# A change to a kernel

A Trainium2 kernel in Tile. Each change is traced through the code before it is run; then its result is given, and at the end why.

## The inputs

The reference program's inputs, by name, type and shape:

~~~text
x: float32 [4, 1024, 256]
ctx_1024: float32 [4, 77, 256]
_lenS2: int32 [4]
L0_attn_ln_w: float32 [256]
L0_attn_ln_b: float32 [256]
L0_attn_Wq: float32 [256, 256]
L0_attn_Wk: float32 [256, 256]
L0_attn_Wv: float32 [256, 512]
L0_attn_conv_q: float32 [256, 4]
L0_attn_conv_k: float32 [256, 4]
L0_attn_conv_v: float32 [512, 4]
L0_attn_Wb: float32 [256, 4]
L0_attn_Wa: float32 [256, 4]
L0_attn_A_log: float32 [4]
L0_attn_dt_bias: float32 [4]
L0_attn_Wg: float32 [256, 512]
L0_attn_norm_w: float32 [128]
L0_attn_Wo: float32 [512, 256]
L0_xattn_Wq: float32 [256, 1024]
L0_xattn_Wk: float32 [256, 1024]
L0_xattn_Wv: float32 [256, 1024]
L0_xattn_Wo: float32 [1024, 256]
L0_xattn_q_norm_w: float32 [64]
L0_xattn_k_norm_w: float32 [64]
L0_ffn_router_w: float32 [8, 256]
L0_ffn_gate_w: float32 [8, 256, 512]
L0_ffn_gate_b: float32 [8, 512]
L0_ffn_up_w: float32 [8, 256, 512]
L0_ffn_up_b: float32 [8, 512]
L0_ffn_down_w: float32 [8, 512, 256]
L0_ffn_down_b: float32 [8, 256]
~~~

## The kernel

This version passes the check below. Parts that the changes do not touch are left out, as marked.

~~~python
# ... lines 1 to 4 stand in the diff
from concourse import mybir
from concourse._compat import with_exitstack
F32 = mybir.dt.float32
I32 = mybir.dt.int32
AF = mybir.ActivationFunctionType
ALU = mybir.AluOpType
AX = mybir.AxisListType
PSUM = bass.MemoryType.PSUM
P = 128
B, T, D = 4, 1024, 256
NS = T // P
KC = D // P
H, HK, HV = 4, 64, 128
DV = H * HV
NCH = (2 * D + DV) // P
NQK = 2 * D // P
KCONV = 4
HALO = KCONV - 1
XH, XD, SC = 16, 64, 77
XC = XH * XD // P
# ... lines 25 to 31 stand in the diff
EW = 2 * KC * FF + FC * D
B_G, B_U, B_D = 0, NE * FF, 2 * NE * FF
C_LNW, C_LNB = 0, KC
C_CONV = 2 * KC
C_XQ = C_CONV + NCH * KCONV
C_XK = C_XQ + 1
C_GB = C_XK + 1
C_UB = C_GB + NE * FC
# ... lines 40 to 68 stand in the diff
    narrow[:, N_HEAD : N_HEAD + 2] = k // XD == np.arange(2)
# ... lines 70 to 76 stand in the diff
    nc = tc.nc
    mm = nc.tensor.matmul
    def bc(ap, shape):
        return ap.to_broadcast(shape)
    const = ctx.enter_context(tc.tile_pool(name="const", bufs=1))
    keep = ctx.enter_context(tc.tile_pool(name="keep", bufs=1))
    ps_pool = ctx.enter_context(tc.tile_pool(name="ps", bufs=8, space=PSUM))
    def bank(name):
        return ps_pool.tile([P, 512], F32, tag="bank", name=name)
    sq = const.tile([P, NSQ, P], F32, name="sq")
    nc.sync.dma_start(out=sq, in_=a["consts"])
    nw = const.tile([P, NNARROW], F32, name="nw")
    nc.sync.dma_start(out=nw, in_=a["narrow"])
    cols = const.tile([P, NCOLS], F32, name="cols")
    nc.sync.dma_start(out=cols, in_=a["cols"])
    rows = const.tile([P, NROWS], F32, name="rows")
    nc.sync.dma_start(out=rows, in_=a["rows"])
    ident, le, gt, nge, ones = (sq[:, n, :] for n in (K_ID, K_LE, K_GT, K_NGE, K_ONE))
    rw = const.tile([P, KC, NE], F32, name="rw")
# ... lines 96 to 101 stand in the diff
        nc.sync.dma_start(out=xt, in_=a["x"][:, i * P : (i + 1) * P, :].rearrange("b p d -> p b d"))
        xs.append(xt)
    xg = tc.dram_tile([NROW, D], F32, name="xg")
    yg = tc.dram_tile([NT * P, D], F32, name="yg")
    bd = tc.dram_tile([2 * NE * FC, P], F32, name="bd")
    pbr = bank("pbr")
    nc.tensor.transpose(pbr[0 : 2 * NE * FC, 0:P], cols[:, C_GB:NCOLS], ident)
    br = const.tile([2 * NE * FC, P], F32, name="br")
    nc.vector.tensor_copy(br, pbr[0 : 2 * NE * FC, 0:P])
# ... lines 111 to 119 stand in the diff
    def rsqrt(pool, src, n, eps, scale, name):
        r = pool.tile([P, n], F32, tag=name, name=name, bufs=4)
        nc.vector.tensor_scalar(r, src, scale, eps, ALU.mult, ALU.add)
        nc.gpsimd.tensor_tensor(r, r, nhalf[:, :n], ALU.pow)
        return r
    def layernorm(pool, dst, src, name):
        st = pool.tile([P, 6], F32, tag=f"st{name}", name=f"st{name}", bufs=4)
        mv = pool.tile([P, 2], F32, tag=f"mv{name}", name=f"mv{name}", bufs=4)
        nc.vector.bn_stats(st, src)
        nc.vector.bn_aggr(mv, st)
        r = rsqrt(pool, mv[:, 1:2], 1, EPS, 1.0, f"rs{name}")
        nc.vector.tensor_scalar(dst, src, mv[:, 0:1], r, ALU.subtract, ALU.mult)
    def interleave(*gens):
        gens = list(gens)
        while gens:
            for g in list(gens):
                if next(g, gens) is gens:
                    gens.remove(g)
# ... lines 138 to 144 stand in the diff
    off = 0
    for name, n in (("L0_attn_Wq", D), ("L0_attn_Wk", D), ("L0_attn_Wv", DV)):
        nc.scalar.dma_start(
            out=wqkv[:, :, off : off + n], in_=a[name].rearrange("(c p) n -> p c n", p=P)
        )
        off += n
    nc.scalar.dma_start(out=wba, in_=a["wba"].rearrange("(c p) n -> p c n", p=P))
    wg = wp.tile([P, KC, DV], F32, name="wg")
# ... lines 153 to 170 stand in the diff
            layernorm(slab, n, xs[i][:, b, :], "a")
            nrm.append(n)
        for c in range(KC):
            pt = bank("pt")
            for b in range(B):
                nc.tensor.transpose(
                    pt[:, b * P : (b + 1) * P], nrm[b][:, c * P : (c + 1) * P], ident
# ... lines 178 to 185 stand in the diff
                ALU.add,
            )
        pb = bank("pb")
        pba = pb[:, 0 : B * 2 * H].rearrange("p (b n) -> p b n", b=B)
        for b in range(B):
# ... lines 191 to 197 stand in the diff
                )
        yield
        def small(name):
            return slab.tile([P, B, H], F32, tag=name, name=name)
        beta, za, u, s, s2, p, g = (small(n) for n in ("beta", "za", "u", "s", "s2", "p", "g"))
        nc.scalar.activation(beta, pba[:, :, 0:H], AF.Exp, scale=-1.0)
        nc.vector.tensor_tensor(
            za,
            pba[:, :, H : 2 * H],
            bc(rows[:, R_DT : R_DT + H].unsqueeze(1), [P, B, H]),
            ALU.add,
        )
        nc.vector.tensor_scalar_add(beta, beta, 1.0)
        nc.vector.reciprocal(beta, beta)
        nc.vector.scalar_tensor_tensor(u, za, -1.0, za, ALU.mult, ALU.max)
        nc.scalar.activation(u, u, AF.Exp, scale=-1.0)
        nc.vector.tensor_scalar_add(s, u, 2.0)
        nc.vector.reciprocal(s, s)
# ... lines 216 to 223 left out
        nc.vector.tensor_tensor(g, g, bc(nega.unsqueeze(1), [P, B, H]), ALU.mult)
        nc.vector.tensor_scalar_max(g, g, -1e30)
        pd = bank("pd")
        for n, m in enumerate((le, gt, ones)):
            mm(
                pd[:, n * B * H : (n + 1) * B * H],
                lhsT=m,
                rhs=g.rearrange("p b h -> p (b h)"),
                start=True,
                stop=True,
            )
# ... lines 235 to 463 stand in the diff
            mm(
                po[:, h * HV : (h + 1) * HV],
                lhsT=bp[:, h, 1, :],
                rhs=y[:, h, :],
                start=False,
                stop=h == H - 1,
            )
        pst = bank("pst")
        for h in range(H):
# ... lines 473 to 493 stand in the diff
        osq = work("sqr", [P, H, HV], bufs=3)
# ... lines 495 to 568 stand in the diff
    kbd = xk.tile([P, XC, B, 2 * SC], F32, name="kbd")
    nc.gpsimd.memset(kbd, 0.0)
    vs = xk.tile([SC, B, XH * XD], F32, name="vs")
    ctx_scope = ExitStack()
    cp = ctx_scope.enter_context(tc.tile_pool(name="cp", bufs=2))
    cx = cp.tile([SC, B, D], F32, name="cx", bufs=1)
    nc.sync.dma_start(out=cx, in_=a["ctx_1024"].rearrange("b s d -> s b d"))
    leni = cp.tile([P, B], I32, name="leni", bufs=1)
# ... lines 577 to 580 left out
    nc.vector.tensor_scalar(alive, lens[:SC], nw[:SC, N_PART : N_PART + 1], None, ALU.is_gt)
    bias = xk.tile([P, B, SC], F32, name="bias")
    for b in range(B):
        nc.vector.tensor_scalar(
            bias[:, b, :], nw[:, N_POS : N_POS + SC], lens[:, b : b + 1], -1e9, ALU.is_ge, ALU.mult
        )
    wqk = xk.tile([P, 1], F32, name="wqk")
    nc.vector.tensor_tensor(wqk, cols[:, C_XQ : C_XQ + 1], cols[:, C_XK : C_XK + 1], ALU.mult)
    cT = cp.tile([P, KC, B * SC], F32, name="cT", bufs=1)
    for c in range(KC):
        pt = bank("pc")
        for b in range(B):
            nc.tensor.transpose(
                pt[:, b * SC : (b + 1) * SC], cx[:, b, c * P : (c + 1) * P], ident[:SC, :SC]
            )
        nc.vector.tensor_copy(cT[:, c, :], pt[:, 0 : B * SC])
    def context(b):
        def projected(w, j):
            ps = bank("pkv")
            for kc in range(KC):
                mm(
                    ps[:SC, :],
                    lhsT=cT[:, kc, b * SC : (b + 1) * SC],
                    rhs=w[:, kc, j * 512 : (j + 1) * 512],
                    start=kc == 0,
                    stop=kc == KC - 1,
                )
            return ps[:SC, :]
        for j in range(2):
            pv = projected(xwv, j)
            yield
            nc.scalar.copy(vs[:, b, j * 512 : (j + 1) * 512], pv)
        for j in range(2):
            pk = projected(xwk, j)
            yield
            pk3 = pk.rearrange("p (h d) -> p h d", d=XD)
            ksq = cp.tile([SC, XH // 2, XD], F32, tag="ksq", name="ksq")
            nc.scalar.activation(ksq, pk3, AF.Square)
            ks = cp.tile([SC, XH // 2], F32, tag="ks", name="ks")
            nc.vector.tensor_reduce(ks, ksq, AX.X, ALU.add)
            kr = cp.tile([SC, XH // 2], F32, tag="kr", name="kr")
            nc.vector.tensor_scalar(kr, ks, 1.0 / XD, EPS, ALU.mult, ALU.add)
            nc.gpsimd.tensor_tensor(kr, kr, nhalf[:SC, : XH // 2], ALU.pow)
            nc.gpsimd.tensor_scalar_mul(kr, kr, alive[:, b : b + 1])
            kn = cp.tile([SC, XH // 2, XD], F32, tag="kn", name="kn", bufs=4)
            nc.vector.tensor_tensor(kn, pk3, bc(kr.unsqueeze(2), [SC, XH // 2, XD]), ALU.mult)
            yield
            pt = bank("pkt")
            for c in range(4):
                nc.tensor.transpose(
                    pt[:, c * SC : (c + 1) * SC],
                    kn[:, 2 * c : 2 * c + 2, :].rearrange("p h d -> p (h d)"),
                    ident[:SC, :SC],
                )
            yield
            for q in range(2):
                r = slice(q * XD, (q + 1) * XD)
                nc.vector.tensor_scalar_mul(
                    kbd[r, 4 * j : 4 * j + 4, b, q * SC : (q + 1) * SC],
                    pt[r, 0 : 4 * SC].rearrange("p (c s) -> p c s", s=SC),
                    wqk[r],
                )
    interleave(*(context(b) for b in range(B)))
    ctx_scope.close()
    xkv_scope.close()
    xq = x_scope.enter_context(tc.tile_pool(name="xq", bufs=2))
    def queries(i, t):
        xT = xp.tile([P, KC, B * P], F32, tag="xT", name="xT", bufs=1)
        for c in range(KC):
            pt = bank("pxt")
            for b in range(B):
                nc.tensor.transpose(
                    pt[:, b * P : (b + 1) * P], xs[i][:, b, c * P : (c + 1) * P], ident
                )
            yield
            nc.scalar.copy(xT[:, c, :], pt)
        t["qT"] = qT = xq.tile([P, XC, B * P], F32, tag="qT", name="qT")
        pss = bank("pss")
        for c in range(XC):
            pp = bank("pq")
            for kc in range(KC):
                mm(
                    pp,
                    lhsT=xwq[:, kc, c * P : (c + 1) * P],
                    rhs=xT[:, kc, :],
                    start=kc == 0,
                    stop=kc == KC - 1,
                )
            yield
            nc.scalar.copy(qT[:, c, :], pp)
            qsq = xp.tile([P, B * P], F32, tag="qsq", name="qsq")
            nc.scalar.activation(qsq, pp, AF.Square)
            yield
            for b in range(B):
                mm(
                    pss[:, b * XH + 2 * c : b * XH + 2 * c + 2],
                    lhsT=qsq[:, b * P : (b + 1) * P],
                    rhs=nw[:, N_HEAD : N_HEAD + 2],
# ... lines 679 to 681 left out
        ss = xp.tile([P, B, XH], F32, tag="qss", name="qss")
        nc.vector.tensor_copy(ss.rearrange("p b h -> p (b h)"), pss[:, 0 : B * XH])
        t["ss"] = ss
    def attend(i, b, t):
        rq = rsqrt(xp, t["ss"][:, b, :], XH, XD * EPS, 1.0, "rq")
        sc = xq.tile([P, XH, SC], F32, tag="sc", name="sc", bufs=4)
        for c0, n in ((0, 3), (3, 3), (6, 2)):
            ps = bank("psc")
            for c in range(c0, c0 + n):
                mm(
# ... lines 692 to 697 left out
            yield
            nc.vector.tensor_tensor(
                sc[:, 2 * c0 : 2 * (c0 + n), :],
                ps[:, 0 : n * 2 * SC].rearrange("p (h s) -> p h s", s=SC),
                bc(rq[:, 2 * c0 : 2 * (c0 + n)].unsqueeze(2), [P, 2 * n, SC]),
                ALU.mult,
            )
        nc.gpsimd.tensor_tensor(sc, sc, bc(bias[:, b : b + 1, :], [P, XH, SC]), ALU.add)
        yield
        top = xp.tile([P, XH], F32, tag="top", name="top", bufs=4)
        nc.vector.tensor_reduce(top, sc, AX.X, ALU.max)
        nc.vector.tensor_tensor(sc, sc, bc(top.unsqueeze(2), [P, XH, SC]), ALU.subtract)
        nc.scalar.activation(sc, sc, AF.Exp)
        yield
        den = xp.tile([P, XH], F32, tag="den", name="den", bufs=4)
        nc.vector.tensor_reduce(den, sc, AX.X, ALU.add)
        nc.vector.reciprocal(den, den)
        nc.gpsimd.tensor_tensor(sc, sc, bc(den.unsqueeze(2), [P, XH, SC]), ALU.mult)
        yield
        oT = xp.tile([P, XC, P], F32, tag="oT", name="oT", bufs=4)
        for g in range(4):
            pt = bank("pat")
            for h in range(4):
                nc.tensor.transpose(pt[:SC, h * P : (h + 1) * P], sc[:, 4 * g + h, :], ident)
            yield
            aT = xp.tile([SC, 4, P], F32, tag="aT", name="aT", bufs=3)
            if g % 2:
                nc.scalar.copy(aT.rearrange("p h t -> p (h t)"), pt[:SC, :])
            else:
                nc.vector.tensor_copy(aT.rearrange("p h t -> p (h t)"), pt[:SC, :])
            po = bank("pav")
            for h in range(4):
                r = slice((h % 2) * XD, (h % 2 + 1) * XD)
                mm(
                    po[r, (h // 2) * P : (h // 2 + 1) * P],
                    lhsT=vs[:, b, (4 * g + h) * XD : (4 * g + h + 1) * XD],
# ... lines 734 to 737 left out
            yield
            nc.scalar.copy(oT[:, 2 * g : 2 * g + 2, :].rearrange("p c t -> p (c t)"), po[:, 0 : 2 * P])
        px = bank("pxo")
        for c in range(XC):
            mm(px[:, 0:D], lhsT=oT[:, c, :], rhs=xwo[:, c, :], start=c == 0, stop=c == XC - 1)
        yield
        x2 = xp.tile([P, D], F32, tag="x2", name="x2")
        nc.vector.tensor_tensor(x2, xs[i][:, b, :], px[:, 0:D], ALU.add)
        layernorm(xp, xs[i][:, b, :], x2, "c")
    t = [{} for _ in range(NS)]
    interleave(queries(0, t[0]))
    for i in range(NS):
        ahead = [queries(i + 1, t[i + 1])] if i + 1 < NS else []
        interleave(*ahead, *(attend(i, b, t[i]) for b in range(B)))
    x_scope.close()
    xw_scope.close()
    ek = ctx.enter_context(tc.tile_pool(name="ek", bufs=1))
    r_scope = ExitStack()
    rp = r_scope.enter_context(tc.tile_pool(name="rp", bufs=1, side="right"))
    wall = ek.tile([P, NE * EW], F32, name="wall")
    for e in range(NE):
        for off, n, w in ((0, "gate_w", FF), (KC * FF, "up_w", FF), (2 * KC * FF, "down_w", D)):
# ... lines 760 to 764 left out
    ball = ek.tile([P, B_D + NE * D], F32, name="ball")
    nc.scalar.dma_start(out=ball[:, 0:B_D].rearrange("p (n c) -> p n c", c=P), in_=bc(bd.rearrange("(o n) c -> o n c", o=1), [P, 2 * NE * FC, P]))
    nc.scalar.dma_start(out=ball[:, B_D:], in_=bc(a["L0_ffn_down_b"].rearrange("(o e) d -> o (e d)", o=1), [P, NE * D]))
    def tiles():
        def t(name, shape, dt=F32):
            return rp.tile(shape, dt, name=name)
        full = t("full", [P, NE, T * B // P])
        nt, upto = t("nt", [P, NE]), t("upto", [P, NE])
        steps = nw[:, N_STEP : N_STEP + T * B // P].unsqueeze(1)
        count = t("count", [P, NE])
        nc.vector.tensor_tensor(count, free, nw[:, N_FREE : N_FREE + NE], ALU.subtract)
        nc.vector.tensor_tensor(
            full, bc(count.unsqueeze(2), [P, NE, T * B // P]), bc(steps, [P, NE, T * B // P]), ALU.is_gt
        )
        nc.vector.tensor_reduce(nt, full, AX.X, ALU.add)
        sq8 = t("sq8", [P, NE, NE])
        lt = nw[:, N_LT : N_LT + NE * NE].rearrange("p (e j) -> p e j", e=NE)
        nc.vector.tensor_tensor(sq8, bc(nt.unsqueeze(1), [P, NE, NE]), lt, ALU.mult)
        nc.vector.tensor_reduce(upto, sq8, AX.X, ALU.add)
        nc.vector.tensor_tensor(upto, upto, nt, ALU.add)
        past = t("past", [P, NT, NE])
        number = bc(nw[:, N_STEP : N_STEP + NT].unsqueeze(2), [P, NT, NE])
        nc.vector.scalar_tensor_tensor(
            past, number, 1.0 / P, bc(upto.unsqueeze(1), [P, NT, NE]), ALU.mult, ALU.is_ge
        )
        ex_, row = t("tex", [P, NT]), t("trow", [P, NT])
        nc.vector.tensor_reduce(ex_, past, AX.X, ALU.add)
        nc.vector.tensor_tensor(past, past, bc(nt.unsqueeze(1), [P, NT, NE]), ALU.mult)
        nc.vector.tensor_reduce(row, past, AX.X, ALU.add)
        nc.vector.scalar_tensor_tensor(
            row, row, -1.0 * P, nw[:, N_STEP : N_STEP + NT], ALU.mult, ALU.add
# ... lines 796 to 798 left out
        ei, ri = (ek.tile([P, NT], I32, name=n) for n in ("ei", "ri"))
# ... lines 800 to 816 left out
    at = ek.tile([P, NS, B, 2], F32, name="at")
# ... lines 818 to 820 left out
    def route(i):
        xT = rp.tile([P, KC, B * P], F32, tag="xT", name="xT3")
        for c in range(KC):
            pt = bank("pet")
# ... lines 825 to 829 left out
        pr = bank("pr")
# ... lines 831 to 840 left out
        pw = rp.tile([P, B, NE], F32, tag="pw", name="pw")
# ... lines 842 to 850 left out
        big, same = (rp.tile([P, B, NE, NE], F32, tag=n, name=n) for n in ("big", "same"))
# ... lines 852 to 872 left out
        both = sel[:, 2].rearrange("p b e -> p (b e)")
# ... lines 874 to 915 left out
    ep = ctx.enter_context(tc.tile_pool(name="ep", bufs=2))
    SP, PE, DVE = (mybir.EngineType.SP, mybir.EngineType.PE, mybir.EngineType.DVE)
# ... lines 918 to 926 left out
    def turned(j):
        t = st[j]
        pt = bank("pmx")
# ... lines 930 to 933 left out
    def hidden(j):
# ... lines 935 to 939 left out
        pg, pu = bank("pgt"), bank("pup")
# ... lines 941 to 949 left out
        sg = ep.tile([P, FF], F32, tag="sg", name="sge", bufs=2)
# ... lines 951 to 955 left out
    def turn_h(j):
        t = st[j]
        pt = bank("pmh")
# ... lines 959 to 978 left out
        for step, ahead in ((fetch, 3), (hidden, 0), (turn_h, -1), (turned, 1), (down, -1)):
# ... lines 980 to 1016 left out
def _laid_out(inputs):
# ... lines 1018 to 1021 left out
    cols = np.concatenate(
        [
# ... lines 1024 to 1026 left out
            np.tile(g["L0_xattn_q_norm_w"], P // XD).reshape(P, 1),
            np.tile(g["L0_xattn_k_norm_w"], P // XD).reshape(P, 1),
# ... lines 1029 to 1033 left out
    row = np.concatenate([g["L0_attn_A_log"], g["L0_attn_dt_bias"], g["L0_attn_norm_w"]])
    arrays = {k: g[k] for k in _WHOLE}
    arrays["cols"] = cols
    arrays["rows"] = np.tile(row[None, :], (P, 1))
# ... lines 1038 to 1056 left out
~~~

## The check

Each version is built for the chip and then run in the instruction-level simulator with its race detector on. The run must end, and the outputs must be finite and agree with the reference within bounds. A version can fail by a data race, a semaphore race, a deadlock, NaN or inf, wrong values, a read of memory that it has not written, or a refusal by the build. The simulator fills memory that was never written with NaN and refuses most reads of bytes that still belong to an earlier tile. Tile gives a tile its slot at its first write; tiles of one tag take their slots in the order in which the code first writes them, while other ready work may be reordered; a deadlock over slots is found when the kernel is built.

## Change 1, to the kernel above

~~~diff
--- before.py
+++ after.py
@@ -1,4 +1,5 @@
 from contextlib import ExitStack
+from itertools import chain
 import numpy as np
 import concourse.bass as bass
 import concourse.tile as tile
@@ -25,7 +26,8 @@
 NE, FF = 8, 512
 FC = FF // P
 EPS = 1e-5
-LEVELS = (2, 4, 8, 16, 32, 64)
+Q = 32
+NQ = P // Q
 NT = (2 * B * T + NE * (P - 1)) // P
 STRIDE = B * T
 NROW = NE * STRIDE + NE * P
@@ -40,29 +42,23 @@
 NCOLS = C_UB + NE * FC
 R_ALOG, R_DT, R_NW = 0, H, 2 * H
 NROWS = 2 * H + HV
-K_ID, K_LE, K_GT, K_NGE, K_ONE, K_M1, K_M1T = range(7)
-K_LEV = 7
-NSQ = K_LEV + len(LEVELS)
+K_ID, K_LE, K_GT, K_NGE, K_ONE = range(5)
+NSQ = 5
 N_POS, N_PART, N_HEAD = 0, SC, SC + 1
 N_LT = N_HEAD + 2
 N_FREE = N_LT + NE * NE
 N_STEP = N_FREE + NE
-NNARROW = N_STEP + max(NT, B * T // P)
+N_UNIT = N_STEP + max(NT, B * T // P)
+NNARROW = N_UNIT + Q * Q // 2
 def _consts():
     k = np.arange(P)[:, None]
     c = np.arange(P)[None, :]
-    def level(m):
-        return (k // m == c // m + 1) & ((c // m) % 2 == 0)
     sq = np.zeros((NSQ, P, P), np.float32)
     sq[K_ID] = k == c
     sq[K_LE] = k <= c
     sq[K_GT] = k > c
     sq[K_NGE] = -1.0 * (c >= k)
     sq[K_ONE] = 1.0
-    sq[K_M1] = level(1)
-    sq[K_M1T] = level(1).T
-    for n, m in enumerate(LEVELS):
-        sq[K_LEV + n] = level(m)
     narrow = np.zeros((P, NNARROW), np.float32)
     narrow[:, N_POS : N_POS + SC] = np.arange(SC)
     narrow[:, N_PART] = np.arange(P)
@@ -70,7 +66,10 @@
     e = np.arange(NE)
     narrow[:, N_LT : N_LT + NE * NE] = (e[None, :] < e[:, None]).reshape(-1)
     narrow[:, N_FREE : N_FREE + NE] = e * STRIDE - 1
-    narrow[:, N_STEP:] = np.arange(NNARROW - N_STEP) * P
+    narrow[:, N_STEP:N_UNIT] = np.arange(N_UNIT - N_STEP) * P
+    unit = np.eye(Q, dtype=np.float32).reshape(Q // 2, 2, Q)
+    narrow[: P // 2, N_UNIT:] = unit[:, 0].reshape(-1)
+    narrow[P // 2 :, N_UNIT:] = unit[:, 1].reshape(-1)
     return np.ascontiguousarray(sq.transpose(1, 0, 2)), narrow
 @with_exitstack
 def kernel_body(ctx: ExitStack, tc: tile.TileContext, a: dict, out: bass.AP):
@@ -96,6 +95,8 @@
     nc.scalar.dma_start(out=rw, in_=a["rwT"].rearrange("(c p) e -> p c e", p=P))
     nhalf = const.tile([P, XH], F32, name="nhalf")
     nc.gpsimd.memset(nhalf, -0.5)
+    phalf = const.tile([P, B], F32, name="phalf")
+    nc.gpsimd.memset(phalf, 0.5)
     xs = []
     for i in range(NS):
         xt = keep.tile([P, B, D], F32, tag=f"xs{i}", name=f"xs{i}")
@@ -111,9 +112,16 @@
     nc.sync.dma_start(out=bd, in_=br)
     zero = const.tile([P, 1, D], F32, name="zero")
     nc.gpsimd.memset(zero, 0.0)
+    ab = tc.dram_tile([2 * NQ * B * H, Q * Q], F32, name="ab")
+    ub = tc.dram_tile([2 * B * P, H * P], F32, name="ub")
+    for j in range(2):
+        nc.scalar.dma_start(
+            out=ub[j * B * P : (j + 1) * B * P, :].rearrange("(p r) (c d) -> p (r c) d", p=P, d=D),
+            in_=bc(zero, [P, B * H * P // D, D]),
+        )
     def clear(i):
         n = NROW // NS
-        nc.sync.dma_start(
+        nc.scalar.dma_start(
             out=xg[i * n : (i + 1) * n, :].rearrange("(p r) d -> p r d", p=P),
             in_=bc(zero, [P, n // P, D]),
         )
@@ -138,7 +146,7 @@
     scan_scope, proj_scope = ExitStack(), ExitStack()
     wp = scan_scope.enter_context(tc.tile_pool(name="dw", bufs=1))
     wk = scan_scope.enter_context(tc.tile_pool(name="dwk", bufs=2))
-    slab = scan_scope.enter_context(tc.tile_pool(name="dslab", bufs=3))
+    slab = scan_scope.enter_context(tc.tile_pool(name="dslab", bufs=2))
     pj = proj_scope.enter_context(tc.tile_pool(name="pj", bufs=1, side="right"))
     wqkv = pj.tile([P, KC, NCH * P], F32, name="wqkv")
     wba = pj.tile([P, KC, 2 * H], F32, name="wba")
@@ -153,18 +161,50 @@
     nc.scalar.dma_start(out=wg, in_=a["L0_attn_Wg"].rearrange("(c p) n -> p c n", p=P))
     wo = wp.tile([P, H, D], F32, name="wo")
     nc.scalar.dma_start(out=wo, in_=a["L0_attn_Wo"].rearrange("(h p) n -> p h n", p=P))
+    pnw = bank("pnw")
+    nc.tensor.transpose(pnw[:, 0:P], rows[:, R_NW : R_NW + HV], ident)
+    nwc = wp.tile([P, 1], F32, name="nwc")
+    nc.vector.tensor_scalar_mul(nwc, pnw[:, 0:1], HV**0.5)
+    nc.vector.tensor_scalar_mul(
+        wo.rearrange("p h n -> p (h n)"), wo.rearrange("p h n -> p (h n)"), nwc
+    )
     nega = pj.tile([P, H], F32, name="nega")
     nc.scalar.activation(nega, rows[:, R_ALOG : R_ALOG + H], AF.Exp)
     nc.vector.tensor_scalar(nega, nega, 1e30, -1.0, ALU.min, ALU.mult)
     state = []
     for b in range(B):
-        s = wp.tile([P, 2, 2 * HV], F32, tag=f"state{b}", name=f"state{b}")
+        s = wp.tile([P, 2, HV], F32, tag=f"state{b}", name=f"state{b}")
         nc.gpsimd.memset(s, 0.0)
         state.append(s)
-    halo = pj.tile([P, NCH, B, HALO], F32, name="halo")
-    nc.gpsimd.memset(halo, 0.0)
+    before = []
+    def convolve(dst, c, nT):
+        w0 = C_CONV + c * KCONV
+        for j in range(2):
+            pp = bank("pp")
+            for kc in range(KC):
+                mm(
+                    pp[:, 0 : 2 * (HALO + P)],
+                    lhsT=wqkv[:, kc, c * P : (c + 1) * P],
+                    rhs=nT[:, kc, 2 * j : 2 * j + 2, :].rearrange("p b t -> p (b t)"),
+                    start=kc == 0,
+                    stop=kc == KC - 1,
+                )
+            yield
+            pre = pp[:, 0 : 2 * (HALO + P)].rearrange("p (b t) -> p b t", b=2)
+            ch = dst[:, 2 * j : 2 * j + 2, :]
+            nc.scalar.activation(ch, pre[:, :, 0:P], AF.Identity, scale=cols[:, w0 : w0 + 1])
+            for n in range(1, KCONV):
+                nc.vector.scalar_tensor_tensor(
+                    ch, pre[:, :, n : n + P], cols[:, w0 + n : w0 + n + 1], ch, ALU.mult, ALU.add
+                )
+        nc.scalar.activation(dst, dst, AF.Silu)
     def project(i, made):
-        nT = slab.tile([P, KC, B * P], F32, tag="nT", name="nT")
+        nT = slab.tile([P, KC, B, HALO + P], F32, tag="nT", name="nT")
+        if i:
+            nc.gpsimd.tensor_copy(nT[:, :, :, 0:HALO], before[-1][:, :, :, P:])
+        else:
+            nc.gpsimd.memset(nT[:, :, :, 0:HALO], 0.0)
+        before.append(nT)
         nrm = []
         for b in range(B):
             n = pj.tile([P, D], F32, tag="nrm", name="nrm", bufs=4)
@@ -178,8 +218,8 @@
                 )
             yield
             nc.vector.tensor_scalar(
-                nT[:, c, :],
-                pt,
+                nT[:, c, :, HALO:],
+                pt.rearrange("p (b t) -> p b t", b=B),
                 cols[:, C_LNW + c : C_LNW + c + 1],
                 cols[:, C_LNB + c : C_LNB + c + 1],
                 ALU.mult,
@@ -191,7 +231,7 @@
             for kc in range(KC):
                 mm(
                     pba[:, b, :],
-                    lhsT=nT[:, kc, b * P : (b + 1) * P],
+                    lhsT=nT[:, kc, b, HALO:],
                     rhs=wba[:, kc, :],
                     start=kc == 0,
                     stop=kc == KC - 1,
@@ -235,229 +275,264 @@
         yield
         ex = slab.tile([P, 3, B, H], F32, tag="ex", name="ex")
         nc.scalar.activation(ex.rearrange("p n b h -> p (n b h)"), pd[:, 0 : 3 * B * H], AF.Exp)
-        nb, cw, cd = (small(n) for n in ("nb", "cw", "cd"))
-        nc.vector.tensor_scalar_mul(nb, beta, -1.0)
-        nc.vector.tensor_scalar_mul(cw, ex[:, 0], -1.0)
-        nc.vector.tensor_tensor(cd, ex[:, 1], beta, ALU.mult)
         el = slab.tile([P, B, 2], F32, tag="el", name="el")
         whole = ex[:, 2].rearrange("p b (r q) -> p b r q", q=2)
         for par in range(2):
             h0 = par * HK
             nc.vector.tensor_copy(el[h0 : h0 + HK], whole[h0 : h0 + HK, :, :, par])
-        chans = []
-        for c in range(NCH):
-            pp = bank("pp")
-            for kc in range(KC):
-                mm(
-                    pp,
-                    lhsT=wqkv[:, kc, c * P : (c + 1) * P],
-                    rhs=nT[:, kc, :],
-                    start=kc == 0,
-                    stop=kc == KC - 1,
-                )
-            yield
-            pre = pj.tile([P, B, HALO + P], F32, tag="pre", name="pre", bufs=2)
-            nc.gpsimd.tensor_copy(pre[:, :, 0:HALO], halo[:, c])
-            nc.scalar.copy(pre[:, :, HALO:], pp.rearrange("p (b t) -> p b t", b=B))
-            nc.gpsimd.tensor_copy(halo[:, c], pre[:, :, P : P + HALO])
-            ch = pj.tile([P, B, P], F32, tag=f"ch{c}", name="ch", bufs=2)
-            w0 = C_CONV + c * KCONV
-            nc.vector.tensor_scalar_mul(ch, pre[:, :, 0:P], cols[:, w0 : w0 + 1])
-            for j in range(1, KCONV):
-                nc.vector.scalar_tensor_tensor(
-                    ch, pre[:, :, j : j + P], cols[:, w0 + j : w0 + j + 1], ch, ALU.mult, ALU.add
-                )
-            nc.scalar.activation(ch, ch, AF.Silu)
-            chans.append(ch)
-        made.update(nT=nT, chans=chans, g=g, ex=ex, nb=nb, cw=cw, cd=cd, el=el)
+        qw = slab.tile([P, B, 2, H], F32, tag="qw", name="qw")
+        nc.vector.tensor_copy(qw[:, :, 0, :], ex[:, 0])
+        nc.vector.tensor_scalar_mul(qw[:, :, 1, :], ex[:, 0], -1.0)
+        kq = [slab.tile([P, 2, B, P], F32, tag=f"kq{r}", name="kq") for r in range(2)]
+        pss = bank("pss")
+        for r in range(2):
+            for n in range(2):
+                yield from convolve(kq[r][:, n], (1 - n) * 2 + r, nT)
+                sqr = wk.tile([P, B, P], F32, tag="sqr", name="sqr", bufs=3)
+                nc.scalar.activation(sqr, kq[r][:, n], AF.Square)
+                yield
+                for b in range(B):
+                    o = (n * B + b) * H + 2 * r
+                    mm(
+                        pss[:, o : o + 2],
+                        lhsT=sqr[:, b, :],
+                        rhs=nw[:, N_HEAD : N_HEAD + 2],
+                        start=True,
+                        stop=True,
+                    )
+        yield
+        eq, rk, ik, nb, cd = (small(n) for n in ("eq", "rk", "ik", "nb", "cd"))
+        both = pss[:, 0 : 2 * B * H].rearrange("p (n b h) -> p n b h", n=2, b=B)
+        nc.vector.tensor_scalar(eq, both[:, 1], 1e-6, EPS * HV * HK, ALU.add, ALU.mult)
+        nc.vector.tensor_scalar_add(ik, both[:, 0], 1e-6)
+        nc.vector.reciprocal(rk, ik)
+        nc.gpsimd.tensor_tensor(ik, ik, bc(phalf.unsqueeze(2), [P, B, H]), ALU.pow)
+        nc.vector.scalar_tensor_tensor(nb, beta, -1.0, rk, ALU.mult, ALU.mult)
+        nc.vector.scalar_tensor_tensor(cd, ex[:, 1], -1.0, nb, ALU.mult, ALU.mult)
+        made.update(nT=nT, kq=kq, g=g, nb=nb, cd=cd, ik=ik, eq=eq, el=el, qw=qw)
+    def values(made):
+        made["v"] = v = [slab.tile([P, B, P], F32, tag=f"v{c}", name="v") for c in range(H)]
+        for c in range(H):
+            yield from convolve(v[c], NQK + c, made["nT"])
     def work(name, shape, **kw):
         return wk.tile(shape, F32, tag=name, name=name, **kw)
-    def scale(dst, src, by, n):
-        nc.gpsimd.tensor_tensor(dst, src, bc(by.unsqueeze(2), [P, H, n]), ALU.mult)
-    def prepare(b, made, t):
-        g, ex, chans = made["g"], made["ex"], made["chans"]
-        pt = bank("ptok")
-        for c in range(NQK):
-            nc.tensor.transpose(pt[:, c * P : (c + 1) * P], chans[c][:, b, :], ident)
+    def prepare(i, b, made, t):
+        g, kq = made["g"], made["kq"]
         ee = work("ee", [P, H, 2, P])
         nc.gpsimd.tensor_tensor(
             ee[:, :, 1, :], bc(le.unsqueeze(1), [P, H, P]), bc(g[:, b, :].unsqueeze(2), [P, H, P]), ALU.mult
         )
         yield
-        pt3 = pt.rearrange("p (h d) -> p h d", d=HK)
-        sqr = work("sqr", [P, 2 * H, HK], bufs=3)
-        nc.scalar.activation(sqr, pt3, AF.Square)
-        ss = slab.tile([P, 2 * H], F32, tag="ss", name="ss", bufs=4)
-        nc.vector.tensor_reduce(ss, sqr, AX.X, ALU.add)
-        rr = rsqrt(slab, ss, 2 * H, 1e-6, 1.0, "rr")
-        nc.gpsimd.tensor_scalar_mul(rr[:, 0:H], rr[:, 0:H], HK**-0.5)
         pe = bank("pe")
         mm(pe, lhsT=gt, rhs=ee[:, :, 1, :], start=True, stop=True)
         nc.scalar.activation(ee[:, :, 0, :], pe.rearrange("p (h t) -> p h t", h=H), AF.Exp)
-        scale(ee[:, :, 0, :], ee[:, :, 0, :], made["nb"][:, b, :], P)
         nc.gpsimd.tensor_tensor(
             ee[:, :, 1, :], ee[:, :, 0, :], bc(nge.unsqueeze(1), [P, H, P]), ALU.mult
         )
         yield
-        qk = work("qk", [P, 2 * H, HK])
-        nc.vector.tensor_tensor(qk, pt3, bc(rr.unsqueeze(2), [P, 2 * H, HK]), ALU.mult)
-        t["kw"], t["kd"] = work("kw", [P, H, HK], bufs=4), work("kd", [P, H, HK], bufs=4)
-        qd = work("qd", [P, H, HK], bufs=3)
-        scale(qd, qk[:, :H], ex[:, 0, b, :], HK)
-        scale(t["kw"], qk[:, H:], made["cw"][:, b, :], HK)
-        scale(t["kd"], qk[:, H:], made["cd"][:, b, :], HK)
+        t["bp"] = bp = work("bp", [P, H, 2, P], bufs=6)
+        for par in range(2):
+            h0 = slice(par * HK, (par + 1) * HK)
+            pk = bank("pk")
+            for r in range(2):
+                mm(
+                    pk[:, r * 2 * P : (r + 1) * 2 * P],
+                    lhsT=kq[r][h0, 0, b, :],
+                    rhs=kq[r][h0, :, b, :],
+                    start=True,
+                    stop=True,
+                )
+            yield
+            for r in range(2):
+                h = 2 * r + par
+                nc.vector.scalar_tensor_tensor(
+                    bp[:, h],
+                    pk[:, r * 2 * P : (r + 1) * 2 * P].rearrange("p (n t) -> p n t", n=2),
+                    made["nb"][:, b, h : h + 1],
+                    ee[:, h],
+                    ALU.mult,
+                    ALU.mult,
+                )
+        for j in range(NQ):
+            r0 = ((i % 2) * NQ + j) * B * H + b * H
+            nc.sync.dma_start(
+                out=ab[r0 : r0 + H, :].rearrange("h (s t) -> s h t", s=Q),
+                in_=bp[j * Q : (j + 1) * Q, :, 0, j * Q : (j + 1) * Q],
+            )
+    def blocks(i, parts):
+        n = NQ * B * H
+        am = slab.tile([P, Q, Q], F32, tag="am", name="am", bufs=1)
+        for half in range(2):
+            nc.sync.dma_start(
+                out=am[half * n : (half + 1) * n].rearrange("p s t -> p (s t)"),
+                in_=ab[(i % 2) * n : (i % 2 + 1) * n, :],
+            )
+        ut = slab.tile([P, Q // 2, Q], F32, tag="ut", name="ut", bufs=1)
+        pr = slab.tile([P, Q // 2, Q], F32, tag="pr", name="pr", bufs=1)
+        nc.gpsimd.tensor_copy(ut.rearrange("p r t -> p (r t)"), nw[:, N_UNIT:])
+        yield
+        for k in range(Q - 1):
+            r, w = k // 2 + 1, Q - 1 - k
+            nc.vector.tensor_tensor(
+                pr[:, :r, :w],
+                bc(ut[:, :r, k : k + 1], [P, r, w]),
+                bc(am[:, k : k + 1, k + 1 :], [P, r, w]),
+                ALU.mult,
+            )
+            nc.vector.tensor_tensor(
+                ut[:, :r, k + 1 :], ut[:, :r, k + 1 :], pr[:, :r, :w], ALU.add
+            )
+            if k % 4 == 3:
+                yield
+        base = (i % 2) * B * P
+        whole = ub[base : base + B * P, :].rearrange(
+            "(b j r q) (h c) -> q j b h r c", b=B, j=NQ, q=2, h=H
+        )
+        for j in range(NQ):
+            for half in range(2):
+                p0 = half * n + j * B * H
+                for b in range(B):
+                    nc.sync.dma_start(
+                        out=whole[half, j, b, :, :, j * Q : (j + 1) * Q],
+                        in_=ut[p0 + b * H : p0 + (b + 1) * H],
+                    )
+        for b in range(B):
+            parts[b]["tt"] = tt = work("tt", [P, H, P], bufs=5)
+            nc.sync.dma_start(
+                out=tt.rearrange("p h t -> p (h t)"), in_=ub[base + b * P : base + (b + 1) * P, :]
+            )
+    def invert(t):
+        bp, tt = t["bp"], t["tt"]
+        pw = bank("pw")
+        for h in range(H):
+            nc.tensor.transpose(pw[:, h * P : (h + 1) * P], tt[:, h, :], ident)
+        yield
+        tr = work("tr", [P, H, P])
+        nc.scalar.copy(tr.rearrange("p h t -> p (h t)"), pw)
+        lo, hi = slice(0, Q), slice(Q, 2 * Q)
+        early, late = (slice(0, Q), slice(2 * Q, 3 * Q)), (slice(Q, 2 * Q), slice(3 * Q, P))
+        pl = bank("pl")
+        for h in range(H):
+            for e, l in zip(early, late):
+                mm(
+                    pl[l, h * Q : (h + 1) * Q],
+                    lhsT=bp[e, h, 0, l],
+                    rhs=tr[e, h, e],
+                    start=True,
+                    stop=True,
+                )
+        yield
+        p1 = work("p1", [P, H, P], bufs=3)
+        for n, l in enumerate(late):
+            (nc.scalar.copy if n else nc.vector.tensor_copy)(
+                p1[l, :, 0:Q], pl[l, 0 : H * Q].rearrange("p (h t) -> p h t", h=H)
+            )
+        pu = bank("pu")
+        for h in range(H):
+            for e, l in zip(early, late):
+                mm(
+                    pu[e, h * Q : (h + 1) * Q],
+                    lhsT=p1[l, h, 0:Q],
+                    rhs=tt[l, h, l],
+                    start=True,
+                    stop=True,
+                )
+            mm(pu[hi, h * Q : (h + 1) * Q], lhsT=tt[hi, h, hi], rhs=p1[hi, h, 0:Q], start=True, stop=True)
+        yield
+        pu3 = pu[:, 0 : H * Q].rearrange("p (h t) -> p h t", h=H)
+        nc.vector.tensor_copy(tr[hi, :, lo], pu3[hi])
+        for n, (e, l) in enumerate(zip(early, late)):
+            (nc.vector.tensor_copy if n else nc.scalar.copy)(tt[e, :, l], pu3[e])
+        e, l = slice(0, P // 2), slice(P // 2, P)
+        pl = bank("pl")
+        for h in range(H):
+            mm(pl[l, h * HK : (h + 1) * HK], lhsT=bp[e, h, 0, l], rhs=tr[e, h, e], start=True, stop=True)
+        yield
+        nc.vector.tensor_copy(p1[l, :, 0:HK], pl[l, 0 : H * HK].rearrange("p (h t) -> p h t", h=H))
+        pu = bank("pu")
+        for h in range(H):
+            mm(pu[e, h * HK : (h + 1) * HK], lhsT=p1[l, h, 0:HK], rhs=tt[l, h, l], start=True, stop=True)
+        yield
+        nc.vector.tensor_copy(tt[e, :, l], pu[e, 0 : H * HK].rearrange("p (h t) -> p h t", h=H))
+    def scan(i, b, made, t):
+        tt, bp, nT, kq = t["tt"], t["bp"], made["nT"], made["kq"]
+        pt = bank("ptok")
+        for n in range(2):
+            for r in range(2):
+                c = 2 * n + r
+                nc.tensor.transpose(pt[:, c * P : (c + 1) * P], kq[r][:, 1 - n, b, :], ident)
         pv = bank("pv")
         for c in range(H):
-            nc.tensor.transpose(pv[:, c * P : (c + 1) * P], chans[NQK + c][:, b, :], ident)
-        yield
-        t["vt"] = work("vt", [P, H, HV], bufs=4)
-        nc.scalar.copy(t["vt"].rearrange("p h v -> p (h v)"), pv)
-        pq = bank("pq")
-        for r in range(2):
-            for n, h0 in enumerate((H, 0)):
-                nc.tensor.transpose(
-                    pq[:, (2 * r + n) * P : (2 * r + n + 1) * P],
-                    qk[:, h0 + 2 * r : h0 + 2 * r + 2, :].rearrange("p h d -> p (h d)"),
-                    ident,
-                )
-        yield
-        kqT = work("kqT", [P, 2, 2, P])
-        nc.scalar.copy(kqT.rearrange("p r n t -> p (r n t)"), pq)
+            nc.tensor.transpose(pv[:, c * P : (c + 1) * P], made["v"][c][:, b, :], ident)
+        yield
+        qk = work("qk", [P, 2 * H, HK])
+        nc.vector.tensor_tensor(
+            qk,
+            pt.rearrange("p (h d) -> p h d", d=HK),
+            bc(made["qw"][:, b].rearrange("p n h -> p (n h)").unsqueeze(2), [P, 2 * H, HK]),
+            ALU.mult,
+        )
+        kd, vt = work("kd", [P, H, HK]), work("vt", [P, H, HV])
+        for h in range(H):
+            nc.scalar.activation(
+                kd[:, h], pt[:, (H + h) * HK : (H + h + 1) * HK], AF.Identity,
+                scale=made["cd"][:, b, h : h + 1],
+            )
+            nc.scalar.activation(
+                vt[:, h], pv[:, h * HV : (h + 1) * HV], AF.Identity,
+                scale=made["ik"][:, b, h : h + 1],
+            )
         pqd = bank("pqd")
         for r in range(2):
             nc.tensor.transpose(
                 pqd[:, r * P : (r + 1) * P],
-                qd[:, 2 * r : 2 * r + 2, :].rearrange("p h d -> p (h d)"),
+                qk[:, 2 * r : 2 * r + 2, :].rearrange("p h d -> p (h d)"),
                 ident,
             )
-        yield
-        t["qdT"] = work("qdT", [P, 2, P], bufs=4)
-        nc.scalar.copy(t["qdT"].rearrange("p r t -> p (r t)"), pqd[:, 0 : 2 * P])
-        t["bp"] = bp = work("bp", [P, H, 2, P], bufs=4)
-        for par in range(2):
-            h0 = par * HK
-            pk = bank("pk")
-            for r in range(2):
-                mm(
-                    pk[:, r * 2 * P : (r + 1) * 2 * P],
-                    lhsT=kqT[h0 : h0 + HK, r, 0, :],
-                    rhs=kqT[h0 : h0 + HK, r, :, :].rearrange("p n t -> p (n t)"),
-                    start=True,
-                    stop=True,
-                )
-            yield
-            nc.vector.tensor_tensor(
-                bp.rearrange("p (r q) n t -> p r q (n t)", q=2)[:, :, par, :],
-                pk.rearrange("p (r x) -> p r x", r=2),
-                ee.rearrange("p (r q) n t -> p r q (n t)", q=2)[:, :, par, :],
-                ALU.mult,
-            )
-    def invert(t):
-        bp = t["bp"]
-        pw = bank("pw")
-        for h in range(H):
-            nc.tensor.transpose(pw[:, h * P : (h + 1) * P], bp[:, h, 0, :], ident)
-        tr = work("tr", [P, H, P], bufs=4)
-        t["tt"] = tt = work("tt", [P, H, P], bufs=4)
-        ib = bc(ident.unsqueeze(1), [P, H, P])
-        m1, m1t = (bc(sq[:, n, :].unsqueeze(1), [P, H, P]) for n in (K_M1, K_M1T))
-        nc.gpsimd.tensor_tensor(tt, bp[:, :, 0, :], m1t, ALU.mult)
-        nc.gpsimd.tensor_tensor(tt, tt, ib, ALU.add)
-        yield
-        nc.vector.tensor_tensor(tr, pw.rearrange("p (h t) -> p h t", h=H), m1, ALU.mult)
-        nc.vector.tensor_tensor(tr, tr, ib, ALU.add)
-        for n, m in enumerate(LEVELS):
-            def half(x, k, m=m):
-                return x.rearrange("p h (j k m) -> p h j k m", k=2, m=m)[:, :, :, k, :]
-            pl = bank("pl")
-            for h in range(H):
-                mm(
-                    pl[:, h * HK : (h + 1) * HK],
-                    lhsT=bp[:, h, 0, :],
-                    rhs=half(tr, 0)[:, h],
-                    start=True,
-                    stop=True,
-                )
-            p1 = work("p1", [P, H, P], bufs=4)
-            nc.gpsimd.memset(half(p1, 1), 0.0)
-            yield
-            mask = half(sq[:, K_LEV + n : K_LEV + n + 1, :], 0)
-            nc.vector.tensor_tensor(
-                half(p1, 0),
-                pl[:, 0 : H * HK].rearrange("p (h j m) -> p h j m", h=H, m=m),
-                bc(mask, [P, H, HK // m, m]),
-                ALU.mult,
-            )
-            pu = bank("pu")
-            for h in range(H):
-                if m < P // 2:
-                    mm(
-                        pu[:, h * HK : (h + 1) * HK],
-                        lhsT=tt[:, h, :],
-                        rhs=half(p1, 0)[:, h],
-                        start=True,
-                        stop=True,
-                    )
-                mm(
-                    pu[:, (H + h) * HK : (H + h + 1) * HK],
-                    lhsT=p1[:, h, :],
-                    rhs=half(tt, 1)[:, h],
-                    start=True,
-                    stop=True,
-                )
-            yield
-            for k, x in ((0, tr), (1, tt)):
-                if k == 1 or m < P // 2:
-                    nc.vector.tensor_tensor(
-                        half(x, k),
-                        half(x, k),
-                        pu[:, k * H * HK : (k + 1) * H * HK].rearrange(
-                            "p (h j m) -> p h j m", h=H, m=m
-                        ),
-                        ALU.add,
-                    )
-    def scan(i, b, made, t):
-        tt, bp, nT = t["tt"], t["bp"], made["nT"]
         pwt = bank("pwt")
         for h in range(H):
             h0 = (h % 2) * HK
             mm(
                 pwt[h0 : h0 + HK, (h // 2) * P : (h // 2 + 1) * P],
-                lhsT=t["kw"][:, h, :],
+                lhsT=qk[:, H + h, :],
                 rhs=tt[:, h, :],
                 start=True,
                 stop=True,
             )
         yield
-        wt = work("qd", [P, 2, P], bufs=3)
+        qdT = work("qdT", [P, 2, P])
+        nc.scalar.copy(qdT.rearrange("p r t -> p (r t)"), pqd[:, 0 : 2 * P])
+        wt = work("wt", [P, 2, P])
         nc.scalar.copy(wt.rearrange("p r t -> p (r t)"), pwt[:, 0 : 2 * P])
         py = bank("py")
         for h in range(H):
             mm(
                 py[:, h * HV : (h + 1) * HV],
                 lhsT=tt[:, h, :],
-                rhs=t["vt"][:, h, :],
+                rhs=vt[:, h, :],
                 start=h == 0,
                 stop=False,
             )
-        for r in range(2):
+        for h in range(H):
+            h0 = slice((h % 2) * HK, (h % 2 + 1) * HK)
             mm(
-                py[:, r * 2 * HV : (r + 1) * 2 * HV],
-                lhsT=wt[:, r, :],
-                rhs=state[b][:, r, :],
+                py[:, h * HV : (h + 1) * HV],
+                lhsT=wt[h0, h // 2, :],
+                rhs=state[b][h0, h // 2, :],
                 start=False,
-                stop=r == 1,
-            )
-        yield
-        y = work("p1", [P, H, HV], bufs=4)
+                stop=h == H - 1,
+            )
+        yield
+        y = work("y", [P, H, HV])
         nc.vector.tensor_copy(y.rearrange("p h v -> p (h v)"), py)
         po = bank("po")
-        for r in range(2):
+        for h in range(H):
+            h0 = slice((h % 2) * HK, (h % 2 + 1) * HK)
             mm(
-                po[:, r * 2 * HV : (r + 1) * 2 * HV],
-                lhsT=t["qdT"][:, r, :],
-                rhs=state[b][:, r, :],
-                start=r == 0,
+                po[:, h * HV : (h + 1) * HV],
+                lhsT=qdT[h0, h // 2, :],
+                rhs=state[b][h0, h // 2, :],
+                start=h == 0,
                 stop=False,
             )
         for h in range(H):
@@ -473,21 +548,15 @@
             h0 = (h % 2) * HK
             mm(
                 pst[h0 : h0 + HK, (h // 2) * HV : (h // 2 + 1) * HV],
-                lhsT=t["kd"][:, h, :],
+                lhsT=kd[:, h, :],
                 rhs=y[:, h, :],
                 start=True,
                 stop=True,
             )
-        for h in range(H):
-            r, q = h // 2, h % 2
-            s = state[b][q * HK : (q + 1) * HK, r, q * HV : (q + 1) * HV]
+        for r in range(2):
+            s = state[b][:, r, :]
             nc.vector.scalar_tensor_tensor(
-                s,
-                s,
-                made["el"][q * HK : (q + 1) * HK, b, r : r + 1],
-                pst[q * HK : (q + 1) * HK, r * HV : (r + 1) * HV],
-                ALU.mult,
-                ALU.add,
+                s, s, made["el"][:, b, r : r + 1], pst[:, r * HV : (r + 1) * HV], ALU.mult, ALU.add
             )
         yield
         po3 = po.rearrange("p (h v) -> p h v", h=H)
@@ -495,74 +564,76 @@
         nc.scalar.activation(osq, po3, AF.Square)
         so = slab.tile([P, H], F32, tag="so", name="so", bufs=4)
         nc.vector.tensor_reduce(so, osq, AX.X, ALU.add)
-        ro = rsqrt(slab, so, H, EPS, 1.0 / HV, "ro")
+        nc.vector.tensor_tensor(so, so, made["eq"][:, b, :], ALU.add)
+        nc.gpsimd.tensor_tensor(so, so, nhalf[:, :H], ALU.pow)
         yield
         pg = bank("pg")
         for kc in range(KC):
             mm(
                 pg,
-                lhsT=nT[:, kc, b * P : (b + 1) * P],
+                lhsT=nT[:, kc, b, HALO:],
                 rhs=wg[:, kc, :],
                 start=kc == 0,
                 stop=kc == KC - 1,
             )
         sg = work("sqr", [P, H, HV], bufs=3)
         nc.scalar.activation(sg, pg.rearrange("p (h v) -> p h v", h=H), AF.Silu)
-        nc.gpsimd.tensor_tensor(
-            sg, sg, bc(rows[:, R_NW : R_NW + HV].unsqueeze(1), [P, H, HV]), ALU.mult
-        )
-        og = work("tr", [P, H, HV], bufs=4)
-        nc.vector.tensor_tensor(og, po3, bc(ro.unsqueeze(2), [P, H, HV]), ALU.mult)
+        og = work("og", [P, H, HV])
+        nc.vector.tensor_tensor(og, po3, bc(so.unsqueeze(2), [P, H, HV]), ALU.mult)
         nc.gpsimd.tensor_tensor(og, og, sg, ALU.mult)
         yield
         pot = bank("pot")
         for h in range(H):
             nc.tensor.transpose(pot[:, h * P : (h + 1) * P], og[:, h, :], ident)
         yield
-        ot = work("tt", [P, H, P], bufs=4)
+        ot = work("ot", [P, H, P])
         nc.scalar.copy(ot.rearrange("p h t -> p (h t)"), pot)
         px = bank("px")
         for h in range(H):
             mm(px[:, 0:D], lhsT=ot[:, h, :], rhs=wo[:, h, :], start=h == 0, stop=h == H - 1)
         yield
-        x1 = work("qd", [P, D], bufs=3)
+        x1 = work("x1", [P, D], bufs=1)
         nc.vector.scalar_tensor_tensor(x1, xs[i][:, b, :], 2.0, px[:, 0:D], ALU.mult, ALU.add)
         layernorm(slab, xs[i][:, b, :], x1, "b")
     made = [{} for _ in range(NS)]
     parts = [[{} for _ in range(B)] for _ in range(NS)]
-    def ready(i, b):
-        while "chans" not in made[i]:
-            yield
-        yield from prepare(b, made[i], parts[i][b])
-    def turn(i, b):
-        if i >= 0:
-            yield from scan(i, b, made[i], parts[i][b])
-        if i + 1 < NS:
-            yield from ready(i + 1, b)
+    def scans(i, *batches):
+        return [scan(i, b, made[i], parts[i][b]) for b in batches]
+    def prepared(i):
+        gens = [prepare(i, b, made[i], parts[i][b]) for b in range(B)]
+        return [chain(*gens[n::2]) for n in range(2)]
+    def inverted(i):
+        gens = [invert(parts[i][b]) for b in range(B)]
+        return [chain(*gens[n::2]) for n in range(2)]
     interleave(project(0, made[0]))
-    interleave(*(ready(0, b) for b in (0, 1)))
+    interleave(*prepared(0))
+    interleave(blocks(0, parts[0]), values(made[0]))
     for i in range(NS):
         clear(i)
-        ahead = [project(i + 1, made[i + 1])] if i + 1 < NS else []
-        interleave(*(invert(parts[i][b]) for b in (0, 1)), *(turn(i - 1, b) for b in (2, 3)), *ahead)
         if i + 1 == NS:
             break
-        interleave(*(invert(parts[i][b]) for b in (2, 3)), *(turn(i, b) for b in (0, 1)))
+        n = i + 1
+        interleave(*inverted(i), project(n, made[n]))
+        interleave(*prepared(n), *scans(i, 0, 1))
+        interleave(blocks(n, parts[n]), *scans(i, 2, 3), values(made[n]))
     proj_scope.close()
     xw_scope, xkv_scope = ExitStack(), ExitStack()
-    xw = xw_scope.enter_context(tc.tile_pool(name="xw", bufs=1, side="right"))
     xkv = xkv_scope.enter_context(tc.tile_pool(name="xkv", bufs=1, side="right"))
+    xwk = xkv.tile([P, KC, XH * XD], F32, name="xwk")
+    xwv = xkv.tile([P, KC, XH * XD], F32, name="xwv")
+    def xload(w, n):
+        nc.sync.dma_start(out=w, in_=a[f"L0_xattn_{n}"].rearrange("(c p) n -> p c n", p=P))
+    xload(xwk, "Wk")
+    xload(xwv, "Wv")
+    interleave(*inverted(i))
+    interleave(*scans(i, 0, 1))
+    interleave(*scans(i, 2, 3))
+    scan_scope.close()
+    xw = xw_scope.enter_context(tc.tile_pool(name="xw", bufs=1))
     xwq = xw.tile([P, KC, XH * XD], F32, name="xwq")
     xwo = xw.tile([P, XC, D], F32, name="xwo")
-    xwk = xkv.tile([P, KC, XH * XD], F32, name="xwk")
-    xwv = xkv.tile([P, KC, XH * XD], F32, name="xwv")
-    for w, n in ((xwk, "Wk"), (xwv, "Wv"), (xwq, "Wq"), (xwo, "Wo")):
-        nc.sync.dma_start(
-            out=w, in_=a[f"L0_xattn_{n}"].rearrange("(c p) n -> p c n", p=P)
-        )
-    interleave(*(invert(parts[i][b]) for b in (2, 3)), *(turn(i, b) for b in (0, 1)))
-    interleave(*(turn(i, b) for b in (2, 3)))
-    scan_scope.close()
+    xload(xwq, "Wq")
+    xload(xwo, "Wo")
     x_scope = ExitStack()
     xk = x_scope.enter_context(tc.tile_pool(name="xk", bufs=1))
     xp = x_scope.enter_context(tc.tile_pool(name="xp", bufs=2))
~~~

### Trace

1. The hunks, in order.
- `chain` import; `LEVELS` gives way to `Q = 32`, `NQ = 4`; level masks leave `sq`; `nw` gains 512 unit columns.
- `phalf` [P, B]; DRAM `ab` [128, 1024] and `ub` [1024, 512], `ub` zero-filled; `clear` moves to the ACT queue.
- `dslab` bufs 3 to 2; bank `pnw` scales `wo`; `state` becomes [P, 2, HV].
- `convolve` reads `pp` directly; `nT` carries the halo through `before`.
- `project` builds `kq`, `pss`, `eq`, `ik`, `nb`, `cd`, `qw`; `values` builds `v`.
- `prepare` stores diagonal blocks to `ab`; `blocks` inverts them and returns them through `ub`; `invert` merges them.
- `scan`: per-head matmuls into `py` and `po` on partition slices `h0`; new tags.
- New interleave order; the `xw` pool opens later.

2. DRAM staging. The zero fill has B·P = 512 rows, so r = 4, c = 2 and (r c) = 8, equal to `B * H * P // D` = 8. In `ab`, `r0 = ((i % 2) * NQ + j) * B * H + b * H` reaches 7·16 + 12 = 124, plus 4 rows gives 128. `n` = 64, so both halves of `am` load rows written by `prepare(i, ·)` in the preceding interleave. In `ub`, row = b·128 + j·32 + 2r + q; the source partitions `half * n + j * 16 + b * 4` match the `ab` row order. The off-diagonal blocks of `ub` keep the zeros, since the later fills land in SBUF `tt`.

3. Recurrence in `blocks`. Half q holds rows 2r + q of the unit matrix. At k = 0, r = 1 covers rows 0 and 1; at k = 30, r = 16 and w = 1. Row s has a nonzero entry in column k only for s ≤ k, which r = k//2 + 1 covers. Only `am[:, k, k+1:]`, the strict upper part, is read. `pr[:, :r, :w]` is written before the add reads it. Both SBUF inputs start at partition 0.

4. Halo. i = 0 memsets columns 0:3; later trips copy `before[-1][:, :, :, P:]`, columns 128:131, before the append. `nT` has 2 slots. `nT(i+1)` is written in the first interleave of trip i and needs `nT(i-1)`, last read by `scans(i-1, 2, 3)` in the previous trip. `pp[:, 0:262]` fits a bank of 512. The taps read one PSUM tensor and one SBUF tensor, which is legal.

5. Slots. `bp` has 6: allocations 0–3 for i = 0, then 4–7 in `prepared(1)`. Numbers 6 and 7 need `bp(0, b=0)` and `bp(0, b=1)`, released by `scans(0, 0, 1)` of the same interleave, which use no tile of `prepare`. `tt` has 5: `tt(n, 0)` takes the spare, the next two follow scans 0 and 1, and the last waits for scan 2, which runs alongside and does not depend on `blocks(n)`. `v` and `kq` hold trips i and i+1 in 2 slots. For banks, `pss` stays live through four convolutions beside one `pp` and two inverts of one or two banks each, under 8.

6. `invert`, row tiles. `pl[l, ...]` takes `lhsT=bp[e, h, 0, l]` with e = 0:32 writing partitions 32:64 and e = 64:96 writing 96:128. These are different row tiles, but different quadrants of the bank. In `pu`, l = 32:64 writes 0:32, l = 96:128 writes 64:96, and `tt[hi, h, hi]` (rows 32:64) writes 32:64. Each quadrant sees one row tile. The reads `p1[l, h, 0:Q]` and `p1[hi, h, 0:Q]` lie in the parts copied; `tr[0:64, h, 0:64]` comes from the full copy of `pw` plus `tr[hi, :, lo]`. The final level writes from one row tile per bank.

7. `pk` in `prepare`. `lhsT=kq[r][h0, 0, b, :]` uses rows 0:64 for par = 0 and 64:128 for par = 1, and `pk = bank("pk")` sits inside the `par` loop, so each row tile has a bank of its own. That line closes it.

8. `py` in `scan`. Do two row tiles share this bank? The old lines used `lhsT=wt[:, r, :]`, all 128 rows. The new loop gives:
- h = 0: `wt[0:64, 0]`, `state[0:64, 0]`, out `py[:, 0:128]`
- h = 1: `wt[64:128, 0]`, `state[64:128, 0]`, out `py[:, 128:256]`
- h = 2: rows 0:64, out `py[:, 256:384]`
- h = 3: rows 64:128, out `py[:, 384:512]`

The stationary operand has 128 columns, so each matmul writes all four quadrants of one bank. The row tile follows the operands' start partition, so it alternates between 0 and 64 on consecutive instructions. The Trainium skill, page "TensorE: Matmul & The Clock Gate", states that matmuls in distinct row groups run concurrently, starting about 4 ns apart. The Trainium skill, page "PSUM — Partial Sum Buffer", states that different row tiles cannot access one bank at the same time, that software has to synchronise them, and that two such writes of one tiling mode into one bank and quadrant raise the collision error, at 4 or more fp32 columns per matmul. Tile gives two TensorE instructions queue order only. The h = 0 and h = 1 matmuls write disjoint columns, and neither reads anything the other makes; as two TensorE instructions they get no wait between them. No `yield` separates them either. The writes are unordered on one bank and quadrant, first in `scans(0, 0, 1)`.

9. `po` in `scan` has the same form: `lhsT=qdT[h0, h // 2, :]` into `po[:, h * HV : (h + 1) * HV]`, rows 0:64 and 64:128 in turn, one bank. It is a second conflict a few instructions later. The flags alone are sound: `start=h == 0` clears the bank's bits on all quadrants, h = 1..3 overwrite their own columns, and the `bp` matmuls accumulate.

10. Remaining places. `pwt` and `pst` use full-row operands and differ only in output partitions. The `state` update reads `pst[:, r*HV:(r+1)*HV]`, whose two halves are written by h = 2r and 2r+1; `el` is written for both parities. `nwc` takes column 0 of the transposed norm row, one weight per value channel, matching the partitions of `wo`. `eq` = (|q|² + 1e-6)·EPS·HV·HK with the factor √HV in `nwc` reproduces the output norm for unnormalised q. The SBUF total cannot be formed, because several pool contents are left out; a refusal for space remains possible.

11. Weighing. No printed line gives a build refusal or a slot cycle, though space is unsummed. The staging, halo and inversion accesses close. The back-to-back matmuls from row tiles 0 and 64 into `py`, and then into `po`, occur in every `scan`, with nothing ordering them. The forecast is a PSUM bank conflict at the state matmuls into `py` in the first scan.

Verdict before the run: it fails with a data race (chance of passing: 10 in 100).

### Result

The version failed with a data race.

~~~text
PsumBankConflict: PSUM bank conflict (core 0): PE WRITE(py_1075) and the earlier PE WRITE(py_1075) both use PSUM bank 3, partitions 0-31, and nothing orders them: the earlier instruction is PE instruction #307 and engine PE is only synchronized with PE instructions through #298. PSUM collision: two Tensor Engine matmuls from different row tiles (stationary operands at SBUF partitions 0 and 64, tiling mode 64x128) write the same PSUM bank quadrant (partitions 0-127 and 0-127) without ordering. The PE array runs different row tiles of one tiling mode concurrently; on trn2 this is NRT error 1004 (PSUM_COLLISION) at 4 or more fp32 columns per matmul and silently wrong sums at 1-2 columns.
Prior Instruction I-1080 :  PE Matmult wait:S[Activation_49]>=87 out=[dt.float32@py_1075_set:[[512, 128], [1, 128]]] in=[dt.float32@state0_140_set:[[256, 64], [1, 128]], dt.float32@wt_1073_set:[[256, 64], [1, 128]]] start_tensor_calc=False stop_tensor_calc=False tile_size=(64, 128) tile_position=(0, 0) 
Current Instruction I-1081 :  PE Matmult out=[dt.float32@py_1075_set+128:[[512, 128], [1, 128]]] in=[dt.float32@state0_140_set+16384:[[256, 64], [1, 128]], dt.float32@wt_1073_set+16384:[[256, 64], [1, 128]]] start_tensor_calc=False stop_tensor_calc=False tile_size=(64, 128) tile_position=(64, 0) 
~~~

## Trying a fix

Step 8 found this: `py_1075` in bank 3 takes PE instruction #307 from `state0_140` rows 0, then I-1081 from row 64, with PE synchronized only through #298. Step 9's `po` repeats it. Each parity needs its own bank in both places; `state` can stay compact.

~~~diff
--- before.py
+++ after.py
@@ -505,11 +505,11 @@
         wt = work("wt", [P, 2, P])
         nc.scalar.copy(wt.rearrange("p r t -> p (r t)"), pwt[:, 0 : 2 * P])
-        py = bank("py")
+        py = [bank("py") for _ in range(2)]
         for h in range(H):
             mm(
-                py[:, h * HV : (h + 1) * HV],
+                py[h % 2][:, (h // 2) * HV : (h // 2 + 1) * HV],
                 lhsT=tt[:, h, :],
                 rhs=vt[:, h, :],
-                start=h == 0,
+                start=h < 2,
                 stop=False,
             )
@@ -517,30 +517,34 @@
             h0 = slice((h % 2) * HK, (h % 2 + 1) * HK)
             mm(
-                py[:, h * HV : (h + 1) * HV],
+                py[h % 2][:, (h // 2) * HV : (h // 2 + 1) * HV],
                 lhsT=wt[h0, h // 2, :],
                 rhs=state[b][h0, h // 2, :],
                 start=False,
-                stop=h == H - 1,
+                stop=h >= H - 2,
             )
         yield
         y = work("y", [P, H, HV])
-        nc.vector.tensor_copy(y.rearrange("p h v -> p (h v)"), py)
-        po = bank("po")
+        for par in range(2):
+            nc.vector.tensor_copy(
+                y.rearrange("p (r q) v -> p q r v", q=2)[:, par, :, :],
+                py[par][:, 0 : 2 * HV].rearrange("p (r v) -> p r v", r=2),
+            )
+        po = [bank("po") for _ in range(2)]
         for h in range(H):
             h0 = slice((h % 2) * HK, (h % 2 + 1) * HK)
             mm(
-                po[:, h * HV : (h + 1) * HV],
+                po[h % 2][:, (h // 2) * HV : (h // 2 + 1) * HV],
                 lhsT=qdT[h0, h // 2, :],
                 rhs=state[b][h0, h // 2, :],
-                start=h == 0,
+                start=h < 2,
                 stop=False,
             )
         for h in range(H):
             mm(
-                po[:, h * HV : (h + 1) * HV],
+                po[h % 2][:, (h // 2) * HV : (h // 2 + 1) * HV],
                 lhsT=bp[:, h, 1, :],
                 rhs=y[:, h, :],
                 start=False,
-                stop=h == H - 1,
+                stop=h >= H - 2,
             )
         pst = bank("pst")
@@ -560,7 +564,10 @@
             )
         yield
-        po3 = po.rearrange("p (h v) -> p h v", h=H)
+        po3 = [x[:, 0 : 2 * HV].rearrange("p (r v) -> p r v", r=2) for x in po]
         osq = work("sqr", [P, H, HV], bufs=3)
-        nc.scalar.activation(osq, po3, AF.Square)
+        for par in range(2):
+            nc.scalar.activation(
+                osq.rearrange("p (r q) v -> p q r v", q=2)[:, par, :, :], po3[par], AF.Square
+            )
         so = slab.tile([P, H], F32, tag="so", name="so", bufs=4)
         nc.vector.tensor_reduce(so, osq, AX.X, ALU.add)
@@ -580,5 +587,11 @@
         nc.scalar.activation(sg, pg.rearrange("p (h v) -> p h v", h=H), AF.Silu)
         og = work("og", [P, H, HV])
-        nc.vector.tensor_tensor(og, po3, bc(so.unsqueeze(2), [P, H, HV]), ALU.mult)
+        for par in range(2):
+            nc.vector.tensor_tensor(
+                og.rearrange("p (r q) v -> p q r v", q=2)[:, par, :, :],
+                po3[par],
+                bc(so.rearrange("p (r q) -> p q r", q=2)[:, par, :].unsqueeze(2), [P, 2, HV]),
+                ALU.mult,
+            )
         nc.gpsimd.tensor_tensor(og, og, sg, ALU.mult)
         yield
~~~

Each `py` and `po` bank now takes 64-row matmuls from one row tile only, and each bank starts its own accumulation. A scan holds at most three banks, so two scans reach five and two `prepare` generators add two: seven of eight. The full-row matmuls beside row tile 64 belong to another tiling mode. What remains is a later fault that the race hid, such as SBUF reuse or wrong values. Chance of passing: 77 in 100.

The patched version passed the check.

The pass confirms that banks split by parity remove the conflict, that eight banks suffice and that the values hold; the patched version was not run on a chip. The count of three banks for a scan is that of code order: the first `po` matmuls do not read `y`, so they may run before both `py` banks are copied out, and a scan can then hold four. This cures the fault, since no `py` or `po` bank now takes both row tiles. It gives up one more bank each for `py` and `po` and splits three operations in two, while `state` stays compact. No run tested the `po` hunks alone, and the printed lines show no other place to mend.

## Why change 1 failed

The rule is that of the Trainium skill, page "PSUM — Partial Sum Buffer": different row tiles may not access one bank at the same time, and software must synchronise them. Before the change, `wt[:, r, :]` and `state[b][:, r, :]` spanned all 128 rows, so these matmuls had no row tiles. A chip would be harmed too: each matmul writes 128 fp32 columns, and that page reports error 1004 from 4 columns up.

The trace in hindsight. The forecast was right, and step 8 decided it.

Step 5 is false in "use no tile of `prepare`": `scan` reads `bp[:, h, 1, :]`, allocated by `prepare` for trip 0; it needs none from trip 1, so the slot argument holds. Step 5 also counts one convolution too many for `pss`: its first write follows the first convolution, so its slot is held through the other three, which only eases the bank count. Step 10 is false in "differ only in output partitions": the `pwt` and `pst` outputs also move in columns with `h // 2`.

Step 10 left space unsummed because of left-out lines; the first run reaching simulation settles space and slot cycles for the failing version, and the pass settles them for the patched version. No run reported the `po` conflict of step 9, and the patched version removes it with the first.

To carry over. When a change slices matmul operands along partitions, so that `lhsT` and `rhs` start at different partitions in different instructions, list bank and output quadrants for each matmul. Different row tiles of one tiling mode that write one bank and quadrant can collide even on disjoint columns unless something beyond queue order orders them.
